# A change to a kernel

A Trainium2 kernel in raw Bass. Each change is traced through the code before it is run; then its result is given, and at the end why.

## The inputs

The reference program's inputs, by name, type and shape:

~~~text
x: float32 [8, 128, 512]
itok_B_0_15: int32 [8]
condB_coeff: float32 [8]
itok_B_3_7: int32 [8]
itok_B_0_2: int32 [8]
mask_Bx4096x4096_ik1: int32 [8, 512, 512]
L0_cond_W: float32 [512, 512]
L0_cond_lora_A: float32 [16, 512, 16]
L0_cond_lora_B: float32 [16, 16, 512]
L1_cond_W: float32 [512, 512]
L1_cond_b: float32 [512]
L2_cond_A: float32 [8, 512, 16]
L2_cond_B: float32 [8, 16, 512]
L3_cond_W: float32 [512, 512]
L3_cond_lora_A: float32 [5, 512, 32]
L3_cond_lora_B_w: float32 [512, 32]
~~~

## The kernel

This version passes the check below. Parts that the changes do not touch are left out, as marked.

~~~python
from contextlib import ExitStack
import concourse.bass as bass
from concourse import mybir
F32 = mybir.dt.float32
F32R = mybir.dt.float32r
I32 = mybir.dt.int32
ALU = mybir.AluOpType
ACT = mybir.ActivationFunctionType
def build(nc, x, idx0, coeff, idx2, idx3, mask, W0, A0, B0, W1, bias, A2, B2, W3, A3, Bw, out):
    P = 128
    NB, S, D = x.shape
    C = D // P
    PAIRS = NB // 2
    R0 = A0.shape[2]
    R2 = A2.shape[2]
    R3 = A3.shape[2]
    HALF = P // 2
    assert S == P and R0 == 16 and R2 == 16 and R3 == 32 and NB * R2 == P
    ctx = ExitStack()
    with ctx:
        def sb(name, shape, dt=F32):
            return ctx.enter_context(nc.sbuf_tensor(name, shape, dt))
        def ps(name, shape):
            return ctx.enter_context(nc.psum_tensor(name, shape, F32))
        def sem(name):
            return ctx.enter_context(nc.semaphore(name))
        def f32(ap):
            return ap.bitcast(F32)
        x_nat = sb("x_nat", [P, 2, 2, D])
        stage_a = sb("stage_a", [P, C, D])
        stage_b = sb("stage_b", [P, C, D])
        w0_hi, w0_lo = sb("w0_hi", [P, C, D], F32R), sb("w0_lo", [P, C, D], F32R)
        w1_t = sb("w1_t", [P, C, D])
        w3_hi, w3_lo = sb("w3_hi", [P, C, D], F32R), sb("w3_lo", [P, C, D], F32R)
        xt_hi, xt_lo = sb("xt_hi", [P, C, 2 * P], F32R), sb("xt_lo", [P, C, 2 * P], F32R)
        pair_a = sb("pair_a_hi", [P, C, 2 * P], F32R), sb("pair_a_lo", [P, C, 2 * P], F32R)
# ... lines 37 to 42 stand in the diff
        mix = sb("mix", [P, 2, C, D])
        m_hi, m_lo = sb("m_hi", [P, 2, C, D], F32R), sb("m_lo", [P, 2, C, D], F32R)
        a0 = sb("a0", [P, C, NB, R0])
        b2 = sb("b2", [P, D])
        a3 = sb("a3", [P, C, NB * R3])
        a0_st = sb("a0_st", [P, C, NB, 2, 2, R0], F32R)
        b0 = sb("b0", [P, D])
        b0_hi, b0_lo = sb("b0_hi", [P, 2, D], F32R), sb("b0_lo", [P, 2, D], F32R)
        xr = sb("xr", [P, 2 * P], F32R)
        xr_st = sb("xr_st", [P, 2 * P], F32R)
        a2_hi, a2_lo = sb("a2_hi", [P, C, P], F32R), sb("a2_lo", [P, C, P], F32R)
        d_hi, d_lo = sb("d_hi", [P, C, NB, HALF], F32R), sb("d_lo", [P, C, NB, HALF], F32R)
        uw_st = sb("uw_st", [P, 2, P], F32R)
        bw_t = sb("bw_t", [P, D])
        h_t = sb("h_t", [P, 2, P])
        same = sb("same", [P, 2, P])
        g_hl = sb("g_hl", [P, 2, D], F32R)
        up = sb("up", [P, 2, 2, D], F32R)
        ident = sb("ident", [P, P])
        bias_bc = sb("bias_bc", [P, D])
        c_bc = sb("c_bc", [P, NB])
        c_two = sb("c_two", [P, NB])
        c_neg = sb("c_neg", [P, NB])
        lo_row = sb("lo_row", [P, 1])
        idx_sb = sb("idx_sb", [1, 3, NB], I32)
        a2 = a0[:].rearrange("p c b r -> p c (b r)")
        bw_nat = x2_nat[:, 1, 0:C * R3].rearrange("p (q r) -> p q r", q=C)
        bw_rep = x2_nat[:, 0, :].rearrange("p (q n) -> p q n", q=C)
        p_tr = [ps(f"p_tr{i}", [P, D]) for i in range(2)]
        p_l0 = ps("p_l0", [P, C, 2 * P])
        p_l1 = ps("p_l1", [P, D])
        p_dn = ps("p_dn", [P, 2, 2 * P])
        p_out = [ps(f"p_out{i}", [P, D]) for i in range(2)]
        in_idx0, in_idx, bw_ok = sem("in_idx0"), sem("in_idx"), sem("bw_ok")
        in_small, in_bw = sem("in_small"), sem("in_bw")
        in_x = [sem(f"in_x{i}") for i in range(2)]
# ... lines 79 to 114 stand in the diff
            return sum(k in BOTH for k, _ in USES[:n + 1])
        block = ctx.enter_context(nc.Block())
        def sample_indices(engine, t, last):
            _, regs = nc.values_load_multi_w_load_instructions(
                idx_sb[0:1, t, :], engines=[engine], min_val=0, max_val=last)
            return regs
        @block.sync
        def _(sp):
            def load_x(p):
                if p >= 2:
                    sp.wait_ge(tr_full, use("x", 2 * (p - 2) + 1) + 1)
                sp.dma_start(x_nat[:, p % 2], x[2 * p:2 * p + 2].rearrange("b t d -> t b d")).then_inc(in_x[p % 2], 16)
            def load_mask(b):
                if b >= 2:
                    sp.wait_ge(ml_ok, 2 * (b - 1))
                sp.dma_start(mix[:, b % 2].bitcast(I32), mask[b].rearrange("(c p) o -> p c o", p=P)).then_inc(in_mask[b % 2], 16)
            sp.dma_start(idx_sb[0:1, 0, :], idx0.rearrange("(a n) -> a n", a=1)).then_inc(in_idx0, 16)
# ... lines 132 to 165 stand in the diff
            for i in range(C):
                sp.wait_ge(stored[i], 16 * len(range(i, NB - 2, C)))
            sp.wait_ge(stored_last, 32)
        @block.gpsimd
        def _(pool):
            pool.memset(ident[:], 0.0).then_inc(zero_ok, 1)
            pool.wait_ge(zero_ok, 1)
            pool.affine_select(out=ident[:], in_=ident[:], compare_op=ALU.not_equal, fill=1.0, base=0,
                               pattern=[[-1, P]], channel_multiplier=1).then_inc(ident_ok, 1)
            pool.wait_ge(in_idx0, 16)
            i0 = sample_indices(mybir.EngineType.Pool, 0, B0.shape[0] - 1)
            def load_b0(p):
                if p >= 1:
                    pool.wait_ge(b0l_ok, p)
                for s in range(2):
                    pool.dma_start(b0[s * HALF:(s + 1) * HALF],
                                   B0[bass.ds(i0[2 * p + s], 1)].to_broadcast([4, R0, D])).then_inc(in_b0, 16)
            load_b0(0)
            pool.memset(f32(xr_st[:]), 0.0).then_inc(const_ok, 1)
            pool.memset(lo_row[:], 0.0).then_inc(const_ok, 1)
            pool.wait_ge(const_ok, 2)
            for s in range(2):
                pool.memset(lo_row[s * HALF + 32:s * HALF + 64], -1.0).then_inc(const_ok, 1)
            pool.wait_ge(in_small, 32)
            pool.wait_ge(const_ok, 4)
            pool.tensor_scalar(c_two[:], c_bc[:], 2.0, None, ALU.mult).then_inc(const_ok, 1)
            pool.tensor_scalar(c_neg[:], c_bc[:], -1.0, None, ALU.mult).then_inc(const_ok, 1)
            load_b0(1)
# ... lines 194 to 199 stand in the diff
            pool.memset(f32(up[:]), 0.0).then_inc(zero_ok, 1)
            pool.wait_ge(zero_ok, 5)
            for step, side in enumerate((1, -1)):
                for g in range(2):
                    pool.affine_select(out=same[:, g, :].rearrange("p (b r) -> p b r", r=R2),
                                       in_=same[:, g, :].rearrange("p (b r) -> p b r", r=R2),
                                       compare_op=ALU.is_ge, fill=0.0,
                                       base=side * 4 * g * R3 + (R3 - 1 if side < 0 else 0),
                                       pattern=[[-side * R3, NB], [0, R2]],
# ... lines 209 to 211 left out
            def load_up(p):
                if p >= 1:
                    pool.wait_ge(out_full, 2 * p)
                for s in range(2):
                    b = 2 * p + s
                    for h in range(2):
                        pool.dma_start(f32(up[h * HALF:h * HALF + R2, s]),
                                       f32(g_hl[b * R2:(b + 1) * R2, :, :])).then_inc(in_up, 16)
            load_b0(2)
            pool.wait_ge(gl_ok, 1)
            load_up(0)
            load_b0(3)
            for p in range(1, PAIRS):
                load_up(p)
                for b in (2 * p - 2, 2 * p - 1):
                    pool.wait_ge(out_ok, b + 1)
# ... lines 228 to 238 stand in the diff
                n = use(kind, b)
                act.wait_ge(tr_full, n + 1)
                s = b % 2
                cp(dst[:, :, s * P:(s + 1) * P], p_tr[n % 2][:].rearrange("p (c t) -> p c t", c=C)).then_inc(tr_act, 1)
            def x1_high(p, h):
                act.wait_ge(l0_full, 2 * p + h + 1)
                cp(x1_of(p)[0][:, 2 * h:2 * h + 2, :], p_l0[:, 2 * h:2 * h + 2, :]).then_inc(x1h_ok, 1)
            def b0_high(p):
                act.wait_ge(in_b0, 32 * (p + 1))
# ... lines 248 to 271 stand in the diff
                rows = slice(s * HALF, (s + 1) * HALF)
# ... lines 273 to 373 stand in the diff
            out_copy(NB - 1)
        @block.vector
        def _(dve):
            def lo(o, full, hi):
                return nc.vector.tensor_tensor(o, full, f32(hi), ALU.subtract)
            def transposed_lo(kind, b, hi, dst):
                n = use(kind, b)
                dve.wait_ge(tr_act, n + 1)
                cols = slice((b % 2) * P, (b % 2 + 1) * P)
                lo(dst[:, :, cols], p_tr[n % 2][:].rearrange("p (c t) -> p c t", c=C), hi[:, :, cols]).then_inc(tr_dve, 1)
            def x1_low(p, h):
                dve.wait_ge(x1h_ok, 2 * p + h + 1)
                at = slice(2 * h, 2 * h + 2)
                hi, low = x1_of(p)
                lo(low[:, at], p_l0[:, at], hi[:, at]).then_inc(x1l_ok, 1)
            def b0_low(p):
                dve.wait_ge(b0h_ok, p + 1)
                lo(b0_lo[:, p % 2], b0[:], b0_hi[:, p % 2]).then_inc(b0l_ok, 1)
            def xr_stack(p):
                dve.wait_ge(xr_ok, p + 1)
                for s in range(2):
                    rows, cols = slice(s * HALF, (s + 1) * HALF), slice(s * P, (s + 1) * P)
# ... lines 396 to 413 stand in the diff
            def uw_low(b):
                s = b % 2
                dve.wait_ge(uwh_ok, b + 1)
                rows, other = slice(s * HALF, (s + 1) * HALF), slice((1 - s) * HALF, (2 - s) * HALF)
# ... lines 418 to 433 stand in the diff
                   p_tr[n % 2][:].rearrange("p (c b r) -> p (c b) r", c=C, r=R2),
                   d_hi[:, :, :, 0:R2].rearrange("p c b r -> p (c b) r")).then_inc(tr_dve, 1)
                dve.wait_ge(ht_full, 1)
# ... lines 437 to 495 stand in the diff
                    x2_bias(2 * p + 1)
                    xr_stack(p + 1)
                    m_low(2 * p + 2)
                    mix_weights(2 * p + 3)
# ... lines 500 to 506 stand in the diff
                    x2_bias(2 * p + 1)
                transposed_lo("x2", 2 * p, *x2_of(p))
                transposed_lo("x2", 2 * p + 1, *x2_of(p))
                if p + 2 < PAIRS:
# ... lines 511 to 518 stand in the diff
            uw_low(NB - 1)
        @block.tensor
        def _(pe):
            mm = nc.tensor.matmul
            def bank_free(n):
                if n >= 2:
                    pe.wait_ge(tr_act, n - 1)
                    if dve_reads(n - 2):
                        pe.wait_ge(tr_dve, dve_reads(n - 2))
            def transpose4(kind, i, blocks):
                n = use(kind, i)
                bank_free(n)
# ... lines 531 to 536 stand in the diff
            def transpose_x2(b):
                pe.wait_ge(x2_ok, b + 1)
                transpose4("x2", b, lambda c: x2_nat[:, b % 2, c * P:(c + 1) * P])
# ... lines 540 to 575 stand in the diff
                    pe.wait_ge(x2_ok, b)
                tok = slice((b % 2) * P, (b % 2 + 1) * P)
                x1_hi, x1_lo = x1_of(b // 2)
                for c in range(C):
                    if c % 2 == 0:
                        pe.wait_ge(ml_ok, 2 * b + c // 2 + 1)
                    mm(p_l1[:], x1_hi[:, c, tok], m_hi[:, b % 2, c], start=(c == 0), stop=False)
                    mm(p_l1[:], x1_hi[:, c, tok], m_lo[:, b % 2, c], start=False, stop=False)
                    t = mm(p_l1[:], x1_lo[:, c, tok], m_hi[:, b % 2, c], start=False, stop=(c == C - 1))
                t.then_inc(l1_full, 1)
            def down2(p):
                pe.wait_ge(tr_act, use("x2", 2 * p + 1) + 1)
                pe.wait_ge(tr_dve, dve_reads(use("x2", 2 * p + 1)))
                if p == 0:
                    pe.wait_ge(tr_dve, dve_reads(use("b2", 0)))
                    pe.wait_ge(adapt_l, 2)
                else:
                    pe.wait_ge(uwl_ok, 2 * p)
                pe.wait_ge(xrst_ok, 2 * min(p + 2, PAIRS))
                x2_hi, x2_lo = x2_of(p)
                for c in range(C):
                    wh = d_hi[:, c, 2 * p:2 * p + 2].rearrange("p b r -> p (b r)")
                    wl = d_lo[:, c, 2 * p:2 * p + 2].rearrange("p b r -> p (b r)")
                    mm(p_dn[:, 1], wh, x2_hi[:, c], start=(c == 0), stop=False)
                    mm(p_dn[:, 1], wh, x2_lo[:, c], start=False, stop=False)
                    t = mm(p_dn[:, 1], wl, x2_hi[:, c], start=False, stop=(c == C - 1))
                t.then_inc(dn2_full, 1)
            def layer23(b):
                s = b % 2
                tok = slice(s * P, (s + 1) * P)
# ... lines 606 to 612 stand in the diff
                for c in range(C):
                    mm(po[:], x2_hi[:, c, tok], w3_hi[:, c], start=(c == 0), stop=False)
                    mm(po[:], x2_hi[:, c, tok], w3_lo[:, c], start=False, stop=False)
                    mm(po[:], x2_lo[:, c, tok], w3_hi[:, c], start=False, stop=False)
# ... lines 617 to 623 stand in the diff
                pe.wait_ge(in_b2, 16 * NB)
                transpose4("b2", 0, lambda c: b2[:, c * P:(c + 1) * P])
                pe.wait_ge(in_a2, 16 * NB)
                pe.wait_ge(in_a3, 16 * NB)
                for g in range(2):
                    for k in range(C):
# ... lines 630 to 676 stand in the diff
                    layer23(2 * p - 1)
                if p + 2 < PAIRS:
                    transpose_x(2 * p + 4)
                    transpose_x(2 * p + 5)
                if p == 0:
                    adapters()
            down2(PAIRS - 1)
            layer23(NB - 2)
            layer23(NB - 1)
# ... lines 686 to 688 left out
def kernel(**inputs):
# ... lines 690 to 695 left out
    for name in _INS:
        a = _np.ascontiguousarray(inputs[name])
        arrays[f"in_{name}_dram"] = a
        args.append(nc.dram_tensor(f"in_{name}_dram", a.shape, _mybir.dt.from_np(a.dtype), kind="ExternalInput").ap())
    shape = inputs["x"].shape
    args.append(nc.dram_tensor("out_0_dram", shape, _mybir.dt.float32, kind="ExternalOutput").ap())
# ... lines 702 to 704 left out
~~~

## The check

Each version is built for the chip and then run in the instruction-level simulator with its race detector on. The run must end, and the outputs must be finite and agree with the reference within bounds. A version can fail by a data race, a semaphore race, a deadlock, NaN or inf, wrong values, a read of memory that it has not written, or a refusal by the build. The simulator fills memory that was never written with NaN and refuses most reads of bytes that still belong to an earlier tile.

## Change 1, to the kernel above

~~~diff
--- before.py
+++ after.py
@@ -37,6 +37,10 @@
         pair_b = sb("pair_b_hi", [P, C, 2 * P], F32R), sb("pair_b_lo", [P, C, 2 * P], F32R)
         def x1_of(p):
             return pair_b if p == 0 else pair_a
+        def xt_of(p):
+            if p == 1:
+                return m_hi[:, 1, :, 0:2 * P], m_lo[:, 1, :, 0:2 * P]
+            return xt_hi[:], xt_lo[:]
         def x2_of(p):
             return pair_a if p == PAIRS - 1 else pair_b
         x2_nat = sb("x2_nat", [P, 2, D])
@@ -79,36 +83,34 @@
         in_w0 = [sem(f"in_w0{c}") for c in range(C)]
         in_w1, in_w3 = sem("in_w1"), sem("in_w3")
         in_mask = [sem(f"in_mask{i}") for i in range(2)]
-        in_a0 = sem("in_a0")
+        in_a0_first, in_a0 = sem("in_a0_first"), sem("in_a0")
         in_b0 = sem("in_b0")
-        in_a2, in_b2, in_a3, in_up = sem("in_a2"), sem("in_b2"), sem("in_a3"), sem("in_up")
+        in_a2, in_b2, in_a3, in_up, in_upc = (sem(n) for n in ("in_a2", "in_b2", "in_a3", "in_up", "in_upc"))
         stored = [sem(f"stored{i}") for i in range(C)]
         stored_last = sem("stored_last")
         ident_ok, const_ok, zero_ok, fill_ok = sem("ident_ok"), sem("const_ok"), sem("zero_ok"), sem("fill_ok")
-        w0_diag, w1_diag, w3_diag = sem("w0_diag"), sem("w1_diag"), sem("w3_diag")
-        w0h_ok, w0l_ok, w3h_ok, w3l_ok = sem("w0h_ok"), sem("w0l_ok"), sem("w3h_ok"), sem("w3l_ok")
+        w0_diag, w0h_ok, w0l_ok = sem("w0_diag"), sem("w0h_ok"), sem("w0l_ok")
         tr_full, tr_act, tr_dve = sem("tr_full"), sem("tr_act"), sem("tr_dve")
         a0h_ok, a0l_ok = sem("a0h_ok"), sem("a0l_ok")
         b0h_ok, b0l_ok = sem("b0h_ok"), sem("b0l_ok")
         dn0_full, xr_ok, xrst_ok = sem("dn0_full"), sem("xr_ok"), sem("xrst_ok")
         l0_full, x1h_ok, x1l_ok = sem("l0_full"), sem("x1h_ok"), sem("x1l_ok")
-        sign_ok, mix_ok, mh_ok, ml_ok = sem("sign_ok"), sem("mix_ok"), sem("mh_ok"), sem("ml_ok")
+        mix_ok, mh_ok, ml_ok = sem("mix_ok"), sem("mh_ok"), sem("ml_ok")
         l1_full, x2_ok = sem("l1_full"), sem("x2_ok")
         dn2_full, uwh_ok, uwl_ok = sem("dn2_full"), sem("uwh_ok"), sem("uwl_ok")
         out_full, out_ok = sem("out_full"), sem("out_ok")
         adapt_h, adapt_l = sem("adapt_h"), sem("adapt_l")
         ht_full, ht_ok, g_full, gh_ok, gl_ok = (sem(n) for n in ("ht_full", "ht_ok", "g_full", "gh_ok", "gl_ok"))
         upc_h, upc_l = sem("upc_h"), sem("upc_l")
-        USES = [("x", 0), ("x", 1)] + [("w1", c) for c in range(C)] + [("bw", 0), ("x", 2), ("x", 3)]
+        USES = [("x", b) for b in range(4)] + [("w1", c) for c in range(C)]
+        USES += [("w3", c) for c in range(C)] + [("bw", 0)]
         for p in range(PAIRS):
-            if p == 0:
-                USES += [("w3", c) for c in range(C)]
             USES += [("x2", 2 * p), ("x2", 2 * p + 1)]
             if p + 2 < PAIRS:
                 USES += [("x", 2 * p + 4), ("x", 2 * p + 5)]
             if p == 0:
                 USES += [("b2", 0)]
-        BOTH = ("x", "x2", "b2")
+        BOTH = ("x", "x2", "b2", "w3")
         def use(kind, i):
             return USES.index((kind, i))
         def dve_reads(n):
@@ -132,34 +134,30 @@
             load_x(0)
             for c in range(C):
                 sp.dma_start(stage_a[:, c], W0[c * P:(c + 1) * P]).then_inc(in_w0[c], 16)
-            sp.dma_start(stage_b[:], W1.rearrange("(q p) i -> p q i", p=P)).then_inc(in_w1, 16)
+            load_x(1)
             sp.wait_ge(in_idx0, 16)
             i0 = sample_indices(mybir.EngineType.SP, 0, A0.shape[0] - 1)
             for b in range(NB):
-                sp.dma_start(a0[:, :, b, :], A0[bass.ds(i0[b], 1)].rearrange("a (c p) r -> p (a c) r", p=P)).then_inc(in_a0, 16)
+                sp.dma_start(a0[:, :, b, :], A0[bass.ds(i0[b], 1)].rearrange("a (c p) r -> p (a c) r", p=P)).then_inc(
+                    in_a0_first if b < 2 else in_a0, 16)
+            sp.dma_start(stage_b[:], W1.rearrange("(q p) i -> p q i", p=P)).then_inc(in_w1, 16)
             load_mask(0)
-            load_x(1)
             load_mask(1)
             sp.wait_ge(w0l_ok, C)
             sp.dma_start(stage_a[:], W3.rearrange("(q p) i -> p q i", p=P)).then_inc(in_w3, 16)
             sp.wait_ge(in_idx, 32)
             i2 = sample_indices(mybir.EngineType.SP, 1, A2.shape[0] - 1)
-            i3 = sample_indices(mybir.EngineType.SP, 2, A3.shape[0] - 1)
             for b in range(NB):
                 sp.dma_start(b2[b * R2:(b + 1) * R2, :], B2[bass.ds(i2[b], 1)].rearrange("a r i -> (a r) i")).then_inc(in_b2, 16)
-            for b in range(NB):
-                sp.dma_start(a3[:, :, b * R3:(b + 1) * R3], A3[bass.ds(i3[b], 1)].rearrange("a (k p) r -> p (a k) r", p=P)).then_inc(in_a3, 16)
             load_mask(2)
-            sp.wait_ge(a0l_ok, 2)
+            sp.wait_ge(a0l_ok, 4)
             for b in range(NB):
                 sp.dma_start(a2[:, :, b * R2:(b + 1) * R2], A2[bass.ds(i2[b], 1)].rearrange("a (k p) r -> p (a k) r", p=P)).then_inc(in_a2, 16)
+            load_x(2)
             load_mask(3)
-            for p in range(PAIRS):
-                if p + 2 < PAIRS:
-                    load_x(p + 2)
-                if p + 2 < PAIRS:
-                    load_mask(2 * p + 4)
-                    load_mask(2 * p + 5)
+            load_x(3)
+            for b in range(4, NB):
+                load_mask(b)
             for b in (NB - 2, NB - 1):
                 sp.wait_ge(out_ok, b + 1)
                 sp.dma_start(out[b], stage_b[:, b % C]).then_inc(stored_last, 16)
@@ -194,6 +192,10 @@
             pool.wait_ge(in_bw, 16)
             for k in range(4):
                 pool.tensor_copy(bw_rep[:, :, k * R3:(k + 1) * R3], bw_nat).then_inc(bw_ok, 1)
+            pool.wait_ge(in_idx, 32)
+            i3 = sample_indices(mybir.EngineType.Pool, 2, A3.shape[0] - 1)
+            for b in range(NB):
+                pool.dma_start(a3[:, :, b * R3:(b + 1) * R3], A3[bass.ds(i3[b], 1)].rearrange("a (k p) r -> p (a k) r", p=P)).then_inc(in_a3, 16)
             pool.memset(same[:], 1.0).then_inc(zero_ok, 1)
             pool.memset(f32(d_hi[:]), 0.0).then_inc(zero_ok, 1)
             pool.memset(f32(d_lo[:]), 0.0).then_inc(zero_ok, 1)
@@ -228,11 +230,6 @@
                     pool.dma_start(out[b], stage_b[:, b % C]).then_inc(stored[b % C], 16)
         @block.scalar
         def _(act):
-            for i, t in ((1, idx2), (2, idx3)):
-                act.dma_start(idx_sb[0:1, i, :], t.rearrange("(a n) -> a n", a=1)).then_inc(in_idx, 16)
-            act.dma_start(c_bc[:], coeff.rearrange("(a n) -> a n", a=1).to_broadcast([P, NB])).then_inc(in_small, 16)
-            act.dma_start(bias_bc[:], bias.rearrange("(a n) -> a n", a=1).to_broadcast([P, D])).then_inc(in_small, 16)
-            act.dma_start(bw_nat, Bw.rearrange("(q p) r -> p q r", p=P)).then_inc(in_bw, 16)
             def cp(o, i, **kw):
                 return nc.scalar.activation(o, i, ACT.Copy, **kw)
             def transposed_hi(kind, b, dst):
@@ -248,24 +245,24 @@
                 if p >= 2:
                     act.wait_ge(l0_full, 2 * (p - 1))
                 cp(b0_hi[:, p % 2], b0[:]).then_inc(b0h_ok, 1)
+            def a0_high(b, n):
+                for rep in range(2):
+                    cp(a0_st[:, :, b:b + n, rep, 0, :], a0[:, :, b:b + n, :]).then_inc(a0h_ok, 1)
             def xr_high(p):
                 act.wait_ge(dn0_full, p + 1)
                 if p >= 1:
                     act.wait_ge(xrst_ok, 2 * p)
                 cp(xr[:], p_dn[:, 0]).then_inc(xr_ok, 1)
-            def sign_times_c(b):
-                act.wait_ge(in_mask[b % 2], 16 * (b // 2 + 1))
-                for h in range(2):
-                    at = mix[:, b % 2, 2 * h:2 * h + 2]
-                    nc.scalar.activation(at, at.bitcast(I32), ACT.Identity,
-                                         scale=c_two[:, b:b + 1], bias=c_neg[:, b:b + 1]).then_inc(sign_ok, 1)
             def m_high(b, halves=(0, 1)):
                 for h in halves:
                     act.wait_ge(mix_ok, 2 * b + h + 1)
+                    if b == 1:
+                        act.wait_ge(l0_full, 4)
                     if b >= 2:
                         act.wait_ge(l1_full, b - 1)
                     at = slice(2 * h, 2 * h + 2)
-                    cp(m_hi[:, b % 2, at], mix[:, b % 2, at]).then_inc(mh_ok, 1)
+                    nc.scalar.activation(m_hi[:, b % 2, at], mix[:, b % 2, at], ACT.Identity,
+                                         bias=c_neg[:, b:b + 1]).then_inc(mh_ok, 1)
             def uw_high(b):
                 s = b % 2
                 act.wait_ge(dn2_full, b // 2 + 1)
@@ -273,101 +270,100 @@
                 cp(uw_st[rows, s, :], p_dn[rows, 1, s * P:(s + 1) * P]).then_inc(uwh_ok, 1)
             def out_copy(b):
                 act.wait_ge(out_full, b + 1)
-                if b == 0:
-                    act.wait_ge(w3l_ok, 1)
                 if b >= C:
                     act.wait_ge(stored[b % C], 16 * (b // C))
                 cp(stage_b[:, b % C], p_out[b % 2][:]).then_inc(out_ok, 1)
             def adapters_high():
-                act.wait_ge(in_a2, 16 * NB)
-                cp(a2_hi[:], a2).then_inc(adapt_h, 1)
                 act.wait_ge(in_a3, 16 * NB)
                 act.wait_ge(zero_ok, 5)
                 cp(d_hi[:, :, :, 32:64].rearrange("p c b r -> p (c b) r"),
                    a3[:].rearrange("p c (b r) -> p (c b) r", r=R3)).then_inc(adapt_h, 1)
-                for h in range(2):
-                    rows = slice(h * HALF + 32, h * HALF + 64)
-                    for s in range(2):
-                        cp(up[rows, s, 0], bw_t[rows, :]).then_inc(upc_h, 1)
+                act.wait_ge(in_a2, 16 * NB)
+                cp(a2_hi[:], a2).then_inc(adapt_h, 1)
                 n = use("b2", 0)
                 act.wait_ge(tr_full, n + 1)
                 cp(d_hi[:, :, :, 0:R2].rearrange("p c b r -> p (c b) r"),
                    p_tr[n % 2][:].rearrange("p (c b r) -> p (c b) r", c=C, r=R2)).then_inc(tr_act, 1)
+            def g_high():
                 act.wait_ge(g_full, 1)
                 cp(g_hl[:, 0], p_out[0][:]).then_inc(gh_ok, 1)
-            transposed_hi("x", 0, xt_hi)
-            transposed_hi("x", 1, xt_hi)
+            def weights_out(kind, c, dst):
+                n = use(kind, c)
+                act.wait_ge(tr_full, n + 1)
+                cp(dst[:, c], p_tr[n % 2][:]).then_inc(tr_act, 1)
+            transposed_hi("x", 0, xt_of(0)[0])
+            act.dma_start(c_bc[:], coeff.rearrange("(a n) -> a n", a=1).to_broadcast([P, NB])).then_inc(in_small, 16)
+            transposed_hi("x", 1, xt_of(0)[0])
+            for i, t in ((1, idx2), (2, idx3)):
+                act.dma_start(idx_sb[0:1, i, :], t.rearrange("(a n) -> a n", a=1)).then_inc(in_idx, 16)
             for c in range(C):
                 act.wait_ge(w0_diag, c + 1)
                 cp(w0_hi[:, c], stage_a[:, c]).then_inc(w0h_ok, 1)
+            act.wait_ge(in_a0_first, 32)
+            a0_high(0, 2)
+            transposed_hi("x", 2, xt_of(1)[0])
             b0_high(0)
-            act.wait_ge(in_a0, 16 * NB)
-            for rep in range(2):
-                cp(a0_st[:, :, :, rep, 0, :].rearrange("p c b r -> p (c b) r"),
-                   a0[:].rearrange("p c b r -> p (c b) r")).then_inc(a0h_ok, 1)
-            for c in range(C):
-                n = use("w1", c)
-                act.wait_ge(tr_full, n + 1)
-                cp(w1_t[:, c], p_tr[n % 2][:]).then_inc(tr_act, 1)
+            transposed_hi("x", 3, xt_of(1)[0])
             xr_high(0)
+            act.dma_start(bw_nat, Bw.rearrange("(q p) r -> p q r", p=P)).then_inc(in_bw, 16)
+            act.dma_start(bias_bc[:], bias.rearrange("(a n) -> a n", a=1).to_broadcast([P, D])).then_inc(in_small, 16)
+            act.wait_ge(in_a0, 16 * (NB - 2))
+            a0_high(2, NB - 2)
+            x1_high(0, 0)
+            weights_out("w1", 0, w1_t)
+            weights_out("w1", 1, w1_t)
+            x1_high(0, 1)
+            b0_high(1)
+            xr_high(1)
+            weights_out("w1", 2, w1_t)
+            weights_out("w1", 3, w1_t)
+            act.wait_ge(const_ok, 6)
+            m_high(0)
+            x1_high(1, 0)
+            x1_high(1, 1)
+            for c in range(2):
+                weights_out("w3", c, w3_hi)
+            m_high(1)
+            for c in range(2, C):
+                weights_out("w3", c, w3_hi)
             act.wait_ge(tr_full, use("bw", 0) + 1)
             cp(bw_t[:], p_tr[use("bw", 0) % 2][:], scale=0.5).then_inc(tr_act, 1)
-            act.wait_ge(const_ok, 6)
-            sign_times_c(0)
-            x1_high(0, 0)
-            b0_high(1)
-            m_high(0)
-            x1_high(0, 1)
-            transposed_hi("x", 2, xt_hi)
-            transposed_hi("x", 3, xt_hi)
-            xr_high(1)
-            sign_times_c(1)
-            x1_high(1, 0)
-            m_high(1)
-            x1_high(1, 1)
             for p in range(PAIRS):
                 last = p == PAIRS - 1
-                if p == 0:
-                    for c in range(C):
-                        n = use("w3", c)
-                        act.wait_ge(tr_full, n + 1)
-                        cp(stage_b[:, c], p_tr[n % 2][:]).then_inc(tr_act, 1)
-                    sign_times_c(2)
-                    act.wait_ge(w3_diag, C)
-                    cp(w3_hi[:], stage_b[:]).then_inc(w3h_ok, 1)
-                elif not last:
+                if 1 <= p and not last:
                     b0_high(p + 1)
-                    sign_times_c(2 * p + 2)
+                    if p == 1:
+                        g_high()
                     uw_high(2 * p - 2)
                     uw_high(2 * p - 1)
                     m_high(2 * p + 2)
                     xr_high(p + 1)
-                    sign_times_c(2 * p + 3)
                     m_high(2 * p + 3)
                     x1_high(p + 1, 0)
                     x1_high(p + 1, 1)
-                else:
+                elif last:
                     uw_high(2 * p - 2)
                     uw_high(2 * p - 1)
                 if p >= 1:
                     out_copy(2 * p - 2)
-                if p >= 1 and not last:
+                    if not last:
+                        out_copy(2 * p - 1)
+                transposed_hi("x2", 2 * p, x2_of(p)[0])
+                transposed_hi("x2", 2 * p + 1, x2_of(p)[0])
+                if last:
                     out_copy(2 * p - 1)
-                if last:
-                    transposed_hi("x2", 2 * p, x2_of(p)[0])
-                    transposed_hi("x2", 2 * p + 1, x2_of(p)[0])
-                    out_copy(2 * p - 1)
-                else:
-                    transposed_hi("x2", 2 * p, x2_of(p)[0])
-                    transposed_hi("x2", 2 * p + 1, x2_of(p)[0])
                 if p + 2 < PAIRS:
                     transposed_hi("x", 2 * p + 4, xt_hi)
                     transposed_hi("x", 2 * p + 5, xt_hi)
                 if p == 0:
+                    m_high(2)
                     adapters_high()
-                    m_high(2)
-                    sign_times_c(3)
+                    rows = slice(32, 64)
+                    cp(up[rows, 0, 0], bw_t[rows, :]).then_inc(upc_h, 1)
                     m_high(3)
+                    act.wait_ge(upc_l, 1)
+                    for h, s in ((0, 1), (1, 0), (1, 1)):
+                        act.dma_start(f32(up[h * HALF + 32:h * HALF + 64, s]), f32(up[rows, 0])).then_inc(in_upc, 16)
             uw_high(NB - 2)
             uw_high(NB - 1)
             out_copy(NB - 2)
@@ -396,18 +392,17 @@
                     nc.vector.scalar_tensor_tensor(xr_st[rows, cols], f32(xr[rows, cols]), lo_row[rows, 0:1],
                                                    p_dn[rows, 0, cols], ALU.mult, ALU.add).then_inc(xrst_ok, 1)
             def mix_weights(b):
+                dve.wait_ge(in_mask[b % 2], 16 * (b // 2 + 1))
                 for h in range(2):
-                    dve.wait_ge(sign_ok, 2 * b + h + 1)
                     at = slice(2 * h, 2 * h + 2)
-                    nc.vector.tensor_tensor(mix[:, b % 2, at], mix[:, b % 2, at], w1_t[:, at], ALU.add).then_inc(mix_ok, 1)
+                    nc.vector.scalar_tensor_tensor(mix[:, b % 2, at], mix[:, b % 2, at].bitcast(I32), c_two[:, b:b + 1],
+                                                   w1_t[:, at], ALU.mult, ALU.add).then_inc(mix_ok, 1)
             def m_low(b, halves=(0, 1)):
                 for h in halves:
                     dve.wait_ge(mh_ok, 2 * b + h + 1)
                     at = slice(2 * h, 2 * h + 2)
-                    lo(m_lo[:, b % 2, at], mix[:, b % 2, at], m_hi[:, b % 2, at]).then_inc(ml_ok, 1)
-            def add_identity(t, c, done):
-                at = t[:, c, c * P:(c + 1) * P]
-                nc.vector.tensor_tensor(at, at, ident[:], ALU.add).then_inc(done, 1)
+                    nc.vector.scalar_tensor_tensor(m_lo[:, b % 2, at], mix[:, b % 2, at], c_neg[:, b:b + 1],
+                                                   f32(m_hi[:, b % 2, at]), ALU.add, ALU.subtract).then_inc(ml_ok, 1)
             def x2_bias(b):
                 dve.wait_ge(l1_full, b + 1)
                 nc.vector.tensor_tensor(x2_nat[:, b % 2], p_l1[:], bias_bc[:], ALU.add).then_inc(x2_ok, 1)
@@ -418,16 +413,11 @@
                 lo(uw_st[other, s, :], p_dn[rows, 1, s * P:(s + 1) * P], uw_st[rows, s, :]).then_inc(uwl_ok, 1)
             def adapters_low():
                 dve.wait_ge(adapt_h, 1)
-                lo(a2_lo[:], a2, a2_hi[:]).then_inc(adapt_l, 1)
-                dve.wait_ge(adapt_h, 2)
                 lo(d_lo[:, :, :, 32:64].rearrange("p c b r -> p (c b) r"),
                    a3[:].rearrange("p c (b r) -> p (c b) r", r=R3),
                    d_hi[:, :, :, 32:64].rearrange("p c b r -> p (c b) r")).then_inc(adapt_l, 1)
-                for h in range(2):
-                    rows = slice(h * HALF + 32, h * HALF + 64)
-                    for s in range(2):
-                        dve.wait_ge(upc_h, 2 * h + s + 1)
-                        lo(up[rows, s, 1], bw_t[rows, :], up[rows, s, 0]).then_inc(upc_l, 1)
+                dve.wait_ge(adapt_h, 2)
+                lo(a2_lo[:], a2, a2_hi[:]).then_inc(adapt_l, 1)
                 n = use("b2", 0)
                 dve.wait_ge(tr_act, n + 1)
                 lo(d_lo[:, :, :, 0:R2].rearrange("p c b r -> p (c b) r"),
@@ -437,59 +427,69 @@
                 dve.wait_ge(fill_ok, 4)
                 nc.vector.tensor_tensor(h_t[:].rearrange("p g n -> p (g n)"), p_out[1][:, 0:2 * P],
                                         same[:].rearrange("p g n -> p (g n)"), ALU.mult).then_inc(ht_ok, 1)
+            def g_low():
                 dve.wait_ge(gh_ok, 1)
                 lo(g_hl[:, 1], p_out[0][:], g_hl[:, 0]).then_inc(gl_ok, 1)
+            def w3_low(c):
+                n = use("w3", c)
+                dve.wait_ge(tr_act, n + 1)
+                lo(w3_lo[:, c], p_tr[n % 2][:], w3_hi[:, c]).then_inc(tr_dve, 1)
+            def w0_identity(c):
+                dve.wait_ge(in_w0[c], 16)
+                at = stage_a[:, c, c * P:(c + 1) * P]
+                nc.vector.tensor_tensor(at, at, ident[:], ALU.add).then_inc(w0_diag, 1)
             def w0_low(c):
                 dve.wait_ge(w0h_ok, c + 1)
                 lo(w0_lo[:, c], stage_a[:, c], w0_hi[:, c]).then_inc(w0l_ok, 1)
+            def a0_low(b, n, done):
+                for rep in range(2):
+                    dve.wait_ge(a0h_ok, done + rep + 1)
+                    lo(a0_st[:, :, b:b + n, rep, 1, :], a0[:, :, b:b + n, :],
+                       a0_st[:, :, b:b + n, rep, 0, :]).then_inc(a0l_ok, 1)
             dve.wait_ge(ident_ok, 1)
-            transposed_lo("x", 0, xt_hi, xt_lo)
-            transposed_lo("x", 1, xt_hi, xt_lo)
-            for c in range(C):
-                dve.wait_ge(in_w0[c], 16)
-                add_identity(stage_a, c, w0_diag)
-                if c >= 1:
-                    w0_low(c - 1)
-            w0_low(C - 1)
+            transposed_lo("x", 0, *xt_of(0))
+            transposed_lo("x", 1, *xt_of(0))
+            w0_identity(0)
+            w0_identity(1)
+            w0_low(0)
+            w0_identity(2)
+            w0_low(1)
+            w0_identity(3)
+            w0_low(2)
+            w0_low(3)
+            a0_low(0, 2, 0)
+            transposed_lo("x", 2, *xt_of(1))
             b0_low(0)
-            for rep in range(2):
-                dve.wait_ge(a0h_ok, rep + 1)
-                lo(a0_st[:, :, :, rep, 1, :].rearrange("p c b r -> p (c b) r"),
-                   a0[:].rearrange("p c b r -> p (c b) r"),
-                   a0_st[:, :, :, rep, 0, :].rearrange("p c b r -> p (c b) r")).then_inc(a0l_ok, 1)
-            for c in range(C):
-                dve.wait_ge(tr_act, use("w1", c) + 1)
-                add_identity(w1_t, c, w1_diag)
+            transposed_lo("x", 3, *xt_of(1))
             dve.wait_ge(const_ok, 4)
             xr_stack(0)
-            dve.wait_ge(w1_diag, C)
+            a0_low(2, NB - 2, 2)
+            x1_low(0, 0)
+            x1_low(0, 1)
+            b0_low(1)
+            xr_stack(1)
+            dve.wait_ge(tr_act, use("w1", C - 1) + 1)
+            dve.wait_ge(const_ok, 6)
             mix_weights(0)
-            x1_low(0, 0)
-            b0_low(1)
             m_low(0)
-            x1_low(0, 1)
-            transposed_lo("x", 2, xt_hi, xt_lo)
-            transposed_lo("x", 3, xt_hi, xt_lo)
-            xr_stack(1)
+            x1_low(1, 0)
+            x1_low(1, 1)
             mix_weights(1)
-            x1_low(1, 0)
+            dve.wait_ge(in_small, 32)
+            for c in range(2):
+                w3_low(c)
             m_low(1)
-            x1_low(1, 1)
-            dve.wait_ge(in_small, 32)
+            x2_bias(0)
+            for c in range(2, C):
+                w3_low(c)
+            x2_bias(1)
             for p in range(PAIRS):
                 last = p == PAIRS - 1
-                if p == 0:
-                    x2_bias(0)
-                    x2_bias(1)
-                    mix_weights(2)
-                    for c in range(C):
-                        dve.wait_ge(tr_act, use("w3", c) + 1)
-                        add_identity(stage_b, c, w3_diag)
-                    dve.wait_ge(w3h_ok, 1)
-                    lo(w3_lo[:], stage_b[:], w3_hi[:]).then_inc(w3l_ok, 1)
-                elif not last:
+                if 1 <= p and not last:
                     b0_low(p + 1)
                     x2_bias(2 * p)
+                    if p == 1:
+                        g_low()
                     mix_weights(2 * p + 2)
                     uw_low(2 * p - 2)
                     uw_low(2 * p - 1)
@@ -500,7 +500,7 @@
                     m_low(2 * p + 3)
                     x1_low(p + 1, 0)
                     x1_low(p + 1, 1)
-                else:
+                elif last:
                     x2_bias(2 * p)
                     uw_low(2 * p - 2)
                     uw_low(2 * p - 1)
@@ -511,8 +511,11 @@
                     transposed_lo("x", 2 * p + 4, xt_hi, xt_lo)
                     transposed_lo("x", 2 * p + 5, xt_hi, xt_lo)
                 if p == 0:
+                    mix_weights(2)
+                    m_low(2)
                     adapters_low()
-                    m_low(2)
+                    dve.wait_ge(upc_h, 1)
+                    lo(up[32:64, 0, 1], bw_t[32:64, :], up[32:64, 0, 0]).then_inc(upc_l, 1)
                     mix_weights(3)
                     m_low(3)
             uw_low(NB - 2)
@@ -531,6 +534,13 @@
                 for c in range(C):
                     t = nc.tensor.transpose(p_tr[n % 2][:, c * P:(c + 1) * P], blocks(c), ident[:])
                 t.then_inc(tr_full, 1)
+            def transpose_weights(kind, i, src):
+                n = use(kind, i)
+                bank_free(n)
+                for c in range(C):
+                    nc.tensor.transpose(p_tr[n % 2][:, c * P:(c + 1) * P], src[:, c, i * P:(i + 1) * P], ident[:])
+                mm(p_tr[n % 2][:, i * P:(i + 1) * P], ident[:], ident[:], start=False, stop=True,
+                   skip_group_check=True).then_inc(tr_full, 1)
             def transpose_x(b):
                 pe.wait_ge(in_x[b // 2 % 2], 16 * (b // 4 + 1))
                 transpose4("x", b, lambda c: x_nat[:, b // 2 % 2, b % 2, c * P:(c + 1) * P])
@@ -540,36 +550,40 @@
             def down0(p):
                 pe.wait_ge(tr_act, use("x", 2 * p + 1) + 1)
                 pe.wait_ge(tr_dve, dve_reads(use("x", 2 * p + 1)))
-                if p == 0:
-                    pe.wait_ge(a0l_ok, 2)
-                else:
+                pe.wait_ge(a0l_ok, 2 if p == 0 else 4)
+                if p >= 1:
                     pe.wait_ge(xrst_ok, 2 * p)
                 if p >= 2:
                     pe.wait_ge(uwl_ok, 2 * (p - 1))
                 for c in range(C):
                     w = a0_st[:, c, 2 * p:2 * p + 2].rearrange("p b e h r -> p (b e h r)")
-                    mm(p_dn[:, 0], w, xt_hi[:, c], start=(c == 0), stop=False)
-                    t = mm(p_dn[:, 0], w, xt_lo[:, c], start=False, stop=(c == C - 1))
+                    mm(p_dn[:, 0], w, xt_of(p)[0][:, c], start=(c == 0), stop=False)
+                    t = mm(p_dn[:, 0], w, xt_of(p)[1][:, c], start=False, stop=(c == C - 1))
                 t.then_inc(dn0_full, 1)
-            def layer0(p, between=lambda: None):
-                if p >= 1:
-                    pe.wait_ge(x1l_ok, 2 * p)
+            def layer0_main(p, q):
+                if p >= 1 and q % 2 == 0:
+                    pe.wait_ge(x1l_ok, 2 * (p - 1) + q // 2 + 1)
+                x_hi, x_lo = xt_of(p)
+                o = slice(q * P, (q + 1) * P)
+                for c in range(C):
+                    if p == 0 and q == 0:
+                        pe.wait_ge(w0l_ok, c + 1)
+                    mm(p_l0[:, q], w0_hi[:, c, o], x_hi[:, c], start=(c == 0), stop=False)
+                    mm(p_l0[:, q], w0_hi[:, c, o], x_lo[:, c], start=False, stop=False)
+                    mm(p_l0[:, q], w0_lo[:, c, o], x_hi[:, c], start=False, stop=False)
+            def layer0_side(p, q):
+                if q == 0:
+                    pe.wait_ge(xrst_ok, 2 * p + 2)
+                    pe.wait_ge(b0l_ok, p + 1)
+                o = slice(q * P, (q + 1) * P)
+                mm(p_l0[:, q], b0_hi[:, p % 2, o], xr_st[:], start=False, stop=False)
+                t = mm(p_l0[:, q], b0_lo[:, p % 2, o], xr_st[:], start=False, stop=True)
+                if q % 2:
+                    t.then_inc(l0_full, 1)
+            def layer0(p):
                 for q in range(C):
-                    o = slice(q * P, (q + 1) * P)
-                    for c in range(C):
-                        if p == 0 and q == 0:
-                            pe.wait_ge(w0l_ok, c + 1)
-                        mm(p_l0[:, q], w0_hi[:, c, o], xt_hi[:, c], start=(c == 0), stop=False)
-                        mm(p_l0[:, q], w0_hi[:, c, o], xt_lo[:, c], start=False, stop=False)
-                        mm(p_l0[:, q], w0_lo[:, c, o], xt_hi[:, c], start=False, stop=False)
-                    if q == 0:
-                        between()
-                        pe.wait_ge(xrst_ok, 2 * p + 2)
-                        pe.wait_ge(b0l_ok, p + 1)
-                    mm(p_l0[:, q], b0_hi[:, p % 2, o], xr_st[:], start=False, stop=False)
-                    t = mm(p_l0[:, q], b0_lo[:, p % 2, o], xr_st[:], start=False, stop=True)
-                    if q % 2:
-                        t.then_inc(l0_full, 1)
+                    layer0_main(p, q)
+                    layer0_side(p, q)
             def layer1(b):
                 pe.wait_ge(x1l_ok, 2 * (b // 2) + 2)
                 if b >= 1:
@@ -606,7 +620,7 @@
                 po = p_out[b % 2]
                 x2_hi, x2_lo = x2_of(b // 2)
                 if b == 0:
-                    pe.wait_ge(w3l_ok, 1)
+                    pe.wait_ge(tr_dve, dve_reads(use("w3", C - 1)))
                     pe.wait_ge(gl_ok, 1)
                 if b >= 2:
                     pe.wait_ge(out_ok, b - 1)
@@ -617,7 +631,7 @@
                 pe.wait_ge(uwl_ok, b + 1)
                 pe.wait_ge(in_up, 64 * (b // 2 + 1))
                 if b == 0:
-                    pe.wait_ge(upc_l, 4)
+                    pe.wait_ge(in_upc, 48)
                 mm(po[:], uw_st[:, s], up[:, s, 0], start=False, stop=False)
                 mm(po[:], uw_st[:, s], up[:, s, 1], start=False, stop=True).then_inc(out_full, 1)
             def adapters():
@@ -630,47 +644,68 @@
                         t = mm(p_out[1][:, g * P:(g + 1) * P], a3[:, k, g * P:(g + 1) * P], a2[:, k, :],
                                start=(k == 0), stop=(k == C - 1))
                 t.then_inc(ht_full, 1)
-                pe.wait_ge(adapt_l, 1)
-                pe.wait_ge(w3l_ok, 1)
+            def up_projection():
+                pe.wait_ge(adapt_l, 2)
+                pe.wait_ge(tr_dve, dve_reads(use("w3", C - 1)))
                 for k in range(C):
                     mm(p_out[0][:], a2_hi[:, k], w3_hi[:, k], start=(k == 0), stop=False)
                     mm(p_out[0][:], a2_hi[:, k], w3_lo[:, k], start=False, stop=False)
                     mm(p_out[0][:], a2_lo[:, k], w3_hi[:, k], start=False, stop=False)
                 pe.wait_ge(ht_ok, 1)
+                pe.wait_ge(tr_act, use("bw", 0) + 1)
                 for g in range(2):
                     t = mm(p_out[0][:], h_t[:, g], bw_t[:], start=False, stop=(g == 1))
                 t.then_inc(g_full, 1)
             pe.wait_ge(ident_ok, 1)
             transpose_x(0)
             transpose_x(1)
-            def first_side_path():
-                pe.wait_ge(in_w1, 16)
-                for i in range(C):
-                    transpose4("w1", i, lambda q: stage_b[:, q, i * P:(i + 1) * P])
-                down0(0)
-                pe.wait_ge(bw_ok, 4)
-                transpose4("bw", 0, lambda c: bw_rep[:, c, :])
-            layer0(0, first_side_path)
+            layer0_main(0, 0)
+            layer0_main(0, 2)
             transpose_x(2)
             transpose_x(3)
+            down0(0)
+            layer0_side(0, 0)
+            layer0_main(0, 1)
+            layer0_side(0, 1)
+            layer0_side(0, 2)
+            layer0_main(0, 3)
+            layer0_side(0, 3)
+            pe.wait_ge(in_w1, 16)
+            transpose_weights("w1", 0, stage_b)
+            transpose_weights("w1", 1, stage_b)
             down0(1)
-            layer0(1)
+            layer0_main(1, 0)
+            layer0_side(1, 0)
+            transpose_weights("w1", 2, stage_b)
+            layer0_main(1, 1)
+            layer0_side(1, 1)
+            transpose_weights("w1", 3, stage_b)
+            for q in (2, 3):
+                layer0_main(1, q)
+                layer0_side(1, q)
             for p in range(PAIRS):
+                if p == 0:
+                    pe.wait_ge(in_w3, 16)
+                    transpose_weights("w3", 0, stage_a)
+                    transpose_weights("w3", 1, stage_a)
                 layer1(2 * p)
+                if p == 0:
+                    transpose_weights("w3", 2, stage_a)
+                    transpose_weights("w3", 3, stage_a)
+                    pe.wait_ge(bw_ok, 4)
+                    transpose4("bw", 0, lambda c: bw_rep[:, c, :])
+                if p == 1:
+                    up_projection()
                 if p >= 1:
                     down2(p - 1)
                 layer1(2 * p + 1)
-                if p == 0:
-                    pe.wait_ge(in_w3, 16)
-                    for i in range(C):
-                        transpose4("w3", i, lambda q: stage_a[:, q, i * P:(i + 1) * P])
-                elif p + 1 < PAIRS:
+                if p >= 1 and p + 1 < PAIRS:
                     down0(p + 1)
                     layer0(p + 1)
                 if p >= 1:
                     layer23(2 * p - 2)
-                if p >= 1 and p + 1 < PAIRS:
-                    layer23(2 * p - 1)
+                    if p + 1 < PAIRS:
+                        layer23(2 * p - 1)
                 transpose_x2(2 * p)
                 transpose_x2(2 * p + 1)
                 if p == PAIRS - 1:
~~~

### Trace

1. Hunks in order, from the passing code's shapes: NB=8, PAIRS=4, and eight PSUM banks imply D=512, C=4.
- `xt_of(1)` places pair 1's x-transposes in `m_hi[:,1]` and `m_lo[:,1]`.
- Semaphores: `in_a0_first` and `in_upc` are added; `sign_ok`, `w1_diag`, `w3_diag`, `w3h_ok` and `w3l_ok` are removed. USES is now x0-3 at 0-3, w1 at 4-7, w3 at 8-11, bw at 12. w3 joins BOTH.
- SP: load order changes, and a0 is split 2+6.
- Pool: takes the A3 loads.
- ACT: later small DMAs, `a0_high`, fused `m_high`, `weights_out`, new main order, one `up` constant replicated by DMA.
- DVE: fused `mix_weights` and `m_low`, `w3_low`, `w0_identity`, `a0_low`, new order.
- PE: `transpose_weights`, split layer0, `up_projection`, and the bw transpose moved behind `layer1(0)`.

2. Does the `m_hi[:,1]` alias collide with mask weights? `m_high(1)` has `act.wait_ge(l0_full, 4)`. Increments 1 and 2 come from sides (0,1) and (0,3), 3 and 4 from (1,1) and (1,3). Matmuls complete in program order, so 4 means pair 1's reads in `down0(1)` and layer0 are finished. `m_low(1)` waits `mh_ok` 3 and 4, behind that same wait. The alias holds.

3. Split layer0: p_l0 is two banks, q 0,1 and q 2,3. PE runs main(0,0), main(0,2), `down0(0)`, side 0, main 1, side 1, side 2, main 3, side 3. A start clears the bits of its whole bank. main(0,1) starts only after q=0 has ended, and main(0,3) after side(0,2), so no open sum loses its bits. For p=1, q=0 waits `x1l_ok` 1 and q=2 waits 2, so the earlier readers are done with each bank.

4. a0: `a0_high(0,2)` follows `in_a0_first` 32 and the rest follows `in_a0` 96. DVE waits `a0h_ok` 1,2 and then 3,4. `down0(0)` needs `a0l_ok` 2 and `down0(1)` needs 4. SP waits 4 before A2 overwrites a0. Counts agree.

5. Constants: ACT issues the bias DMA after `xr_high(0)`. Pool waits `in_small` 32 before c_two, and `xr_stack(0)` needs only `const_ok` 4, reached before that wait. There is no cycle. DVE and ACT both wait `const_ok` 6 before using c_two and c_neg. The algebra is 2·c·mask + w1, then minus c in both high and low parts, which matches the old sign form.

6. `transpose_weights`: four transposes into one bank, then the identity matmul with `start=False` on block i. Does block i still have its written bits? The Trainium skill's PSUM page says a `first_mm` write clears the bits of the whole 2 KiB bank, and a write without it overwrites where the bit is clear. If each transpose carries that flag, c=3 leaves bits only on columns 384-511. For i=0, 1 and 2 the identity would then replace the diagonal block instead of adding to it. The printed lines do not show the flag that `nc.tensor.transpose` sets, so this stands as a probable wrong value, seen only when outputs are compared.

7. w3 chain: n=10 needs `tr_act` 9 and `dve_reads(8)`=5, met by `w3_low(0)`. ACT runs w3 0, 1, `m_high(1)`, then w3 2, 3. DVE runs `w3_low` 0, 1, `m_low(1)`, `x2_bias(0)`, then `w3_low` 2, 3. `x2_bias(0)` needs only `layer1(0)`, already issued. No cycle appears. stage_a is reloaded only after `w0l_ok` 4.

8. bw: who owns its bytes at the new place? `bw_rep = x2_nat[:, 0, :]` and `bw_nat = x2_nat[:, 1, 0:C * R3]` are unchanged. Pool writes bw_rep four times with `bw_ok`. `x2_bias(0)` writes `x2_nat[:, 0]` after only `dve.wait_ge(l1_full, b + 1)`, that is 1. Formerly PE waited `bw_ok` 4 and transposed bw inside layer0(0), ahead of every `l1_full`. Now `layer1(0)` comes first, then w3 2 and 3, then `pe.wait_ge(bw_ok, 4)`.

9. Could another wait order Pool's copies before `x2_bias(0)`? DVE's and ACT's latest Pool waits there are `const_ok` 6, before the copies. `b0_high(1)` waits `in_b0` 64, from `load_b0(1)`, also issued before `pool.wait_ge(in_bw, 16)`. `load_b0(2)` comes later but is not needed until pair 2. `layer1(0)` waits `x1l_ok` 2 and `ml_ok` 1, 2, and none of these carries `bw_ok`. Pool's writes of x2_nat[:,0] and DVE's write of the same bytes therefore have no order.

10. What does the bw transpose read? Its n=12 needs `tr_dve` ≥ `dve_reads(10)`=7: four x plus w3 0, 1, 2. The seventh increment comes from `w3_low(2)`, queued on DVE after `x2_bias(0)`. So when the copies come early, x2 tokens have replaced bw_rep and bw_t is wrong. When the copies come late, they damage x2. `x2_bias(1)` on slot 1 is different: it follows `layer1(1)`, behind PE's `bw_ok` wait, so bw_nat is safe.

11. Rest: `up` rows 32:64 are written after `zero_ok` 5, the replicating DMAs follow `upc_l` 1, and PE waits `in_upc` 48 from three DMAs. `up_projection` waits `adapt_l` 2, w3's `dve_reads` and bw's `tr_act`. `layer23(0)` waits `gl_ok`. These close.

12. Weighing: the unordered Pool and DVE writes of `x2_nat[:, 0]` exist on every schedule, and a detector that follows waits should stop there before the outputs are compared. Wrong values, from bw_t and probably from the cleared bits in step 6, would come next. The forecast is a data race on the bw_rep bytes.

Verdict before the run: it fails with a data race (chance of passing: 4 in 100).

### Result

The version failed with a data race.

~~~text
RaceCondition: Single-core race (core 0)
WRITE(x2_nat) without proper synchronization with prior op WRITE(x2_nat) which is Pool instruction #18, but this WRITE is only synchronized with Pool instructions through #15.
Prior Instruction I-438 :  PL TensorCopy wait:S[in_bw]>=16 out=[dt.float32@x2_nat_set:[[1024, 128], [128, 4], [1, 32]]] in=[dt.float32@x2_nat_set+512:[[1024, 128], [1, 128]]]  update:S[bw_ok]++1
Current Instruction I-901 : DVE TensorTensor wait:S[l1_full]>=1 out=[dt.float32@x2_nat_set:[[1024, 128], [1, 512]]] in=[dt.float32@p_l1_set:[[512, 128], [1, 512]], dt.float32@bias_bc_set:[[512, 128], [1, 512]]] op=AluOpType.add  update:S[x2_ok]++1
~~~

## Trying a fix

Steps 8 to 10 found it: DVE's TensorTensor I-901, `x2_bias(0)`, waits only `l1_full` 1, while Pool's `bw_rep` copies reach instruction #18 and DVE is synchronized through #15. PE's `bw_ok` wait must precede `layer1(0)`. Step 6's likely bit clearing is mended by transposing the diagonal block last.

~~~diff
--- before.py
+++ after.py
@@ -104,5 +104,5 @@
         upc_h, upc_l = sem("upc_h"), sem("upc_l")
         USES = [("x", b) for b in range(4)] + [("w1", c) for c in range(C)]
-        USES += [("w3", c) for c in range(C)] + [("bw", 0)]
+        USES += [("bw", 0)] + [("w3", c) for c in range(C)]
         for p in range(PAIRS):
             USES += [("x2", 2 * p), ("x2", 2 * p + 1)]
@@ -322,4 +322,6 @@
             x1_high(1, 0)
             x1_high(1, 1)
+            act.wait_ge(tr_full, use("bw", 0) + 1)
+            cp(bw_t[:], p_tr[use("bw", 0) % 2][:], scale=0.5).then_inc(tr_act, 1)
             for c in range(2):
                 weights_out("w3", c, w3_hi)
@@ -327,6 +329,4 @@
             for c in range(2, C):
                 weights_out("w3", c, w3_hi)
-            act.wait_ge(tr_full, use("bw", 0) + 1)
-            cp(bw_t[:], p_tr[use("bw", 0) % 2][:], scale=0.5).then_inc(tr_act, 1)
             for p in range(PAIRS):
                 last = p == PAIRS - 1
@@ -538,5 +538,5 @@
                 n = use(kind, i)
                 bank_free(n)
-                for c in range(C):
+                for c in [k for k in range(C) if k != i] + [i]:
                     nc.tensor.transpose(p_tr[n % 2][:, c * P:(c + 1) * P], src[:, c, i * P:(i + 1) * P], ident[:])
                 mm(p_tr[n % 2][:, i * P:(i + 1) * P], ident[:], ident[:], start=False, stop=True,
@@ -686,4 +686,6 @@
             for p in range(PAIRS):
                 if p == 0:
+                    pe.wait_ge(bw_ok, 4)
+                    transpose4("bw", 0, lambda c: bw_rep[:, c, :])
                     pe.wait_ge(in_w3, 16)
                     transpose_weights("w3", 0, stage_a)
@@ -693,6 +695,4 @@
                     transpose_weights("w3", 2, stage_a)
                     transpose_weights("w3", 3, stage_a)
-                    pe.wait_ge(bw_ok, 4)
-                    transpose4("bw", 0, lambda c: bw_rep[:, c, :])
                 if p == 1:
                     up_projection()
~~~

`l1_full` 1 now follows both the `bw_ok` wait and the `bw_rep` reads. With bw as use 8 and w3 as uses 9 to 12, PE and ACT keep the order of USES. The last two w3 uses need `tr_dve` 5 and 6, from `w3_low(0)` and `w3_low(1)`, both ahead of `x2_bias(0)`, so no cycle forms. The transpose order keeps the diagonal block's written bits. Numerical bounds or another race hidden behind this one remain the risk. Chance of passing: 82 in 100.

The patched version passed the check.

The run confirms that with PE's `bw_ok` wait and bw transpose ahead of `layer1(0)` the race is gone; no chip ran it. This cures the fault, and gives up the change's late place for bw. "reach instruction #18" is wrong: by its output offset #18 is the first of four copies, so they run past it. The reordered diagonal block guesses at an unprinted flag; no run tested it alone.

## Why change 1 failed

The rule, as the message puts it, is that a write of bytes that another engine wrote needs proper synchronization with that prior write; in this kernel waits give it. Before the change, the bw transpose stood in `first_side_path`, inside `layer0(0)`. PE's program order then made any `l1_full` count carry `bw_ok` 4 as well as the finished reads of `bw_rep`.

By the code a chip is harmed too: early copies are overwritten before PE reads them, and late copies damage `x2_nat`.

The trace in hindsight. Steps 8 and 9 decided it, and the message confirms them. Step 10 recounts correctly: USES[:11] holds four x and three w3, so `dve_reads(10)` is 7. The counts in steps 2, 3, 4 and 7 also hold.

Step 6 rested on the unprinted flag of `nc.tensor.transpose`. The failing run stopped too early to settle it. The patched version transposes the diagonal block last, so its pass does not show whether the old order gave wrong values.

To carry over. When a step that waits for or reads a scratch buffer is moved later, on any engine, check every writer that reuses those bytes and relied on that step's place ahead of the increment for which the writer waits.
